# Interleaving of kept and recomputed chunks within each period, with new lags for the second-pass pipeline

A Trainium2 kernel in raw Bass, reviewed for correctness before it was run.

## The reference

~~~python
import numpy as np
import jax
import jax.numpy as jnp
def _softmax(x, axis=-1):
    return jax.nn.softmax(x, axis=axis)
def _gelu(x):
    return jax.nn.gelu(x, approximate=True)
def _silu(x):
    return jax.nn.silu(x)
def _sigmoid(x):
    return jax.nn.sigmoid(x)
def _layernorm(x, axis=-1, eps=1e-05):
    m = jnp.mean(x, axis=axis, keepdims=True)
    v = jnp.var(x, axis=axis, keepdims=True)
    return (x - m) / jnp.sqrt(v + eps)
def _scatter_add(tgt, idx, src, axis=0):
    return tgt.at[idx].add(src)
def _segment_sum(src, seg, n):
    return jax.ops.segment_sum(src, seg, n)
kernel_name = 'mk_adj_preln_d2_adj_r2_15b897'
def setup_inputs(seed: int=0):
    np.random.seed(seed)
    _w = jnp.asarray
    def _rec_inputs():
        import jax
        import jax.numpy as jnp
        _gk = jax.random.key(seed)
        x = -0.001547 + 1.001 * jax.random.normal(jax.random.fold_in(_gk, 1), (64, 128, 128), jnp.float32)
        _a = jax.random.bernoulli(jax.random.fold_in(_gk, 2), 0.125, (64, 128, 128))
        _a = jnp.logical_or(_a, jnp.swapaxes(_a, -1, -2))
        _a = jnp.logical_or(_a, jnp.eye(128, dtype=bool))
        adj = _a.astype(jnp.int32)
        return (x, adj)
    x, adj = _rec_inputs()
    def _L0_gnn_setup():
        import jax, jax.numpy as jnp
        import numpy as np
        EPS = 1e-05
        NEG = jnp.float32(-9000000000000000.0)
        def _leaky(z):
            return jnp.where(z >= 0, z, 0.01 * z)
        key = jax.random.key(seed)
        ks = jax.random.split(key, 12)
        B, N, d_in, d_hid, d_out = (4, 256, 128, 128, 128)
        d_mid = d_in // 2
        s = lambda fan: 1.0 / np.sqrt(fan)
        inp = {'x': jax.random.normal(ks[0], (B, N, d_in), dtype=jnp.float32), 'A_init': jax.random.randint(ks[1], (B, N, N), 0, 2, dtype=jnp.int32), 'W1': jax.random.normal(ks[2], (d_mid, d_in), dtype=jnp.float32) * s(d_in), 'b1': jnp.zeros((d_mid,), dtype=jnp.float32), 'g1': jnp.ones((d_mid,), dtype=jnp.float32), 'be1': jnp.zeros((d_mid,), dtype=jnp.float32), 'W2': jax.random.normal(ks[3], (1, d_mid), dtype=jnp.float32) * s(d_mid), 'b2': jnp.zeros((1,), dtype=jnp.float32), 'Wg': jax.random.normal(ks[4], (d_hid, d_in), dtype=jnp.float32) * s(d_in), 'bg': jnp.zeros((d_hid,), dtype=jnp.float32), 'gg': jnp.ones((d_hid,), dtype=jnp.float32), 'beg': jnp.zeros((d_hid,), dtype=jnp.float32), 'Wt': jax.random.normal(ks[5], (d_out, d_in + d_hid), dtype=jnp.float32) * s(d_in + d_hid), 'bt': jnp.zeros((d_out,), dtype=jnp.float32)}
        return inp
    _L0_gnn_all = _L0_gnn_setup()
    _L0_gnn_in = {k: v for k, v in _L0_gnn_all.items() if k in ('W1', 'b1', 'g1', 'be1', 'W2', 'b2', 'Wg', 'bg', 'gg', 'beg', 'Wt', 'bt')}
    del _L0_gnn_all
    def _L1_gnn_setup():
        import jax, jax.numpy as jnp
        import numpy as np
        B, N, F_IN, F_OUT = (8, 1024, 128, 128)
        ALPHA = 0.2
        NEG_INF = -9000000000000000.0
        key = jax.random.key(seed)
        k1, k2, k3, k4 = jax.random.split(key, 4)
        mag = 0.1
        inputs = jax.random.normal(k1, (B, N, F_IN), dtype=jnp.float32)
        adj = jax.random.randint(k2, (B, N, N), 0, 2, dtype=jnp.int32)
        W = jax.random.uniform(k3, (F_IN, F_OUT), dtype=jnp.float32, minval=-mag, maxval=mag)
        a = jax.random.uniform(k4, (2 * F_OUT, 1), dtype=jnp.float32, minval=-mag, maxval=mag)
        return {'inputs': inputs, 'adj': adj, 'W': W, 'a': a}
    _L1_gnn_all = _L1_gnn_setup()
    _L1_gnn_in = {k: v for k, v in _L1_gnn_all.items() if k in ('W', 'a')}
    del _L1_gnn_all
    return {'x': x, 'adj': adj, 'L0_gnn_W1': _L0_gnn_in['W1'], 'L0_gnn_b1': _L0_gnn_in['b1'], 'L0_gnn_g1': _L0_gnn_in['g1'], 'L0_gnn_be1': _L0_gnn_in['be1'], 'L0_gnn_W2': _L0_gnn_in['W2'], 'L0_gnn_b2': _L0_gnn_in['b2'], 'L0_gnn_Wg': _L0_gnn_in['Wg'], 'L0_gnn_bg': _L0_gnn_in['bg'], 'L0_gnn_gg': _L0_gnn_in['gg'], 'L0_gnn_beg': _L0_gnn_in['beg'], 'L0_gnn_Wt': _L0_gnn_in['Wt'], 'L0_gnn_bt': _L0_gnn_in['bt'], 'L1_gnn_W': _L1_gnn_in['W'], 'L1_gnn_a': _L1_gnn_in['a']}
def reference(x, adj, L0_gnn_W1, L0_gnn_b1, L0_gnn_g1, L0_gnn_be1, L0_gnn_W2, L0_gnn_b2, L0_gnn_Wg, L0_gnn_bg, L0_gnn_gg, L0_gnn_beg, L0_gnn_Wt, L0_gnn_bt, L1_gnn_W, L1_gnn_a):
    import jax
    import jax.numpy as jnp
    def _L0_gnn_ref(x, A_init, W1, b1, g1, be1, W2, b2, Wg, bg, gg, beg, Wt, bt):
        import jax, jax.numpy as jnp
        import numpy as np
        EPS = 1e-05
        NEG = jnp.float32(-9000000000000000.0)
        def _leaky(z):
            return jnp.where(z >= 0, z, 0.01 * z)
        D = jnp.abs(x[:, :, None, :] - x[:, None, :, :])
        h = jnp.einsum('bijc,oc->bijo', D, W1) + b1
        m = jnp.mean(h, axis=(0, 1, 2))
        v = jnp.mean((h - m) ** 2, axis=(0, 1, 2))
        h = (h - m) / jnp.sqrt(v + EPS) * g1 + be1
        h = _leaky(h)
        s = jnp.einsum('bijo,uo->biju', h, W2)[..., 0] + b2[0]
        s = jnp.where(A_init > 0, s, NEG)
        A = jax.nn.softmax(s, axis=-1)
        y = jnp.einsum('bij,bjc->bic', A, x)
        y = y @ Wg.T + bg
        mg = jnp.mean(y, axis=(0, 1))
        vg = jnp.mean((y - mg) ** 2, axis=(0, 1))
        y = (y - mg) / jnp.sqrt(vg + EPS) * gg + beg
        y = _leaky(y)
        out = jnp.concatenate([x, y], axis=2) @ Wt.T + bt
        return out
    def _L1_gnn_ref(inputs, adj, W, a):
        import jax, jax.numpy as jnp
        import numpy as np
        B, N, F_IN, F_OUT = (8, 1024, 128, 128)
        ALPHA = 0.2
        NEG_INF = -9000000000000000.0
        h = jnp.einsum('bnf,fo->bno', inputs, W)
        attn_self = h @ a[:F_OUT]
        attn_neigh = h @ a[F_OUT:]
        dense = attn_self + jnp.swapaxes(attn_neigh, 1, 2)
        dense = jnp.where(dense >= 0, dense, ALPHA * dense)
        attention = jnp.where(adj > 0, dense, NEG_INF)
        attention = jax.nn.softmax(attention, axis=1)
        h_prime = jnp.einsum('bnm,bmo->bno', attention, h)
        return jax.nn.elu(h_prime)
    h = jnp.maximum(_layernorm(x, axis=-1), 0.0)
    x = x + _L0_gnn_ref(h, adj, L0_gnn_W1, L0_gnn_b1, L0_gnn_g1, L0_gnn_be1, L0_gnn_W2, L0_gnn_b2, L0_gnn_Wg, L0_gnn_bg, L0_gnn_gg, L0_gnn_beg, L0_gnn_Wt, L0_gnn_bt)
    h = jnp.maximum(_layernorm(x, axis=-1), 0.0)
    x = x + _L1_gnn_ref(h, adj, L1_gnn_W, L1_gnn_a)
    return x
_drawn_inputs = setup_inputs
def setup_inputs(seed=0):
    import zlib
    import numpy as np
    out = dict(_drawn_inputs(seed))
    spreads = {'L0_gnn_b1': (0.0, 0.8),
     'L0_gnn_g1': (1.0, 0.2),
     'L0_gnn_be1': (0.0, 0.405),
     'L0_gnn_bg': (0.0, 0.8),
     'L0_gnn_gg': (1.0, 0.2),
     'L0_gnn_beg': (0.0, 0.1),
     'L0_gnn_bt': (0.0, 0.1)}
    factors = {}
    for name, (base, spread) in spreads.items():
        noise = np.random.default_rng([zlib.crc32(name.encode()), seed]).standard_normal(out[name].shape)
        drawn = base * np.exp(spread * noise) if base else spread * noise
        out[name] = jnp.asarray(drawn.astype(out[name].dtype))
    for name, factor in factors.items():
        out[name] = (out[name] * factor).astype(out[name].dtype)
    return out
~~~

## The kernel before

This version passed the check below.

Parts that the change does not touch are left out, as marked.

~~~python
from contextlib import ExitStack
import numpy as np
import concourse.bass as bass
from concourse import mybir
F32 = mybir.dt.float32
I32 = mybir.dt.int32
ALU = mybir.AluOpType
ACT = mybir.ActivationFunctionType
AX = mybir.AxisListType
B, N, C = 64, 128, 128
MID = 64
EPS = 1e-5
NEG = -9e15
SLOPE0, SLOPE1 = 0.01, 0.2
QUAD = 4
NQ = B // QUAD
PAIRS = float(B * N * N)
BLK = 8
NBLK = N // BLK
WIDE = 1024
BANK = 512
DIAG = 7
LAST = 8
CHUNKS = [[k, NBLK - 2 - k] for k in range(DIAG)] + [None, [DIAG]]
NCH = len(CHUNKS)
TILES = [2] * LAST + [1]
FLAT = sum(TILES) * BANK
PER = 2 * NCH
ROUNDS = 5
ROUND_END = [1, 3, 5, 7, 8]
SLOTS = 6
LAG = 2
KEEP = (0, 1, 2, 3, 4, 5)
KEPT = [k for k in range(PER) if k % NCH in KEEP]
PLAIN = [k for k in range(PER) if k % NCH not in KEEP]
NK, NP = len(KEPT), len(PLAIN)
PLAIN_SLOTS = NP // 2
ZRING = 4
LRING = 6
NR = 2 * ROUNDS
ROUND_ENDS = [e + NCH * c for c in range(2) for e in ROUND_END]
def strip(block):
    return BLK * (block + 1), N - BLK * (block + 1)
def two_layers(nc, x, adj, adj_t, w1, w1_tt, wg_t, wt1_t, wt2_t, l1_w, l1_wt, cols, bt_rows,
               ident_in, fold_in, half_in, out):
    flat = nc.dram_tensor("score_rows", [B, FLAT], F32, kind="Internal").ap()
    kept_dram = nc.dram_tensor("kept_products", [NQ, NK, 128, 2 * BANK], F32, kind="Internal").ap()
    x_n = x.rearrange("b n c -> n b c")
    out_n = out.rearrange("b n c -> n b c")
    adj_n = adj.rearrange("b i j -> i b j")
    adj_tn = adj_t.rearrange("b j i -> j b i")
    with ExitStack() as ctx:
        def sb(name, shape, dt=F32):
            return ctx.enter_context(nc.sbuf_tensor(name, shape, dt))
        def sem(name):
            return ctx.enter_context(nc.semaphore(name))
        w1_sb = sb("w1_sb", [MID, C])
        w1tt_sb = sb("w1tt_sb", [C, 2 * MID])
        wg_sb = sb("wg_sb", [C, C])
        wt1_sb = sb("wt1_sb", [C, C])
        wt2_sb = sb("wt2_sb", [C, C])
        l1w_sb = sb("l1w_sb", [C, C])
        l1wt_sb = sb("l1wt_sb", [C, C])
        col = sb("col", [128, 10])
        G1, BE1, B1, W2, BG, GG, BEG, A1, A2, B2 = (col[:, n:n + 1] for n in range(10))
        bt_sb = sb("bt_sb", [128, C])
        ident = sb("ident", [128, 128])
        fold = sb("fold", [128, 128])
        half = sb("half", [128, NBLK, BLK])
        minus_half = sb("minus_half", [128, 16])
        ones = sb("ones", [MID, 128])
        h_nat = sb("h_nat", [N, B, C])
        h_tr = sb("h_tr", [C, B, N])
        diff = [sb(f"diff{s}", [C, 2, WIDE]) for s in range(SLOTS)]
        relu_all = sb("relu_all", [128, SLOTS, WIDE])
        relu = [relu_all[:, s, :] for s in range(SLOTS)]
        kept = [sb(f"kept{s}", [128, 2 * BANK]) for s in range(ZRING)]
        loaded = kept + [diff[SLOTS - 1][:, g, :] for g in range(2)]
        ln = sb("ln", [128, 256])
        sum_d = sb("sum_d", [128, NQ * NP])
        sum_q = sb("sum_q", [128, NQ * NP])
        kept_st = relu_all[:, :, :].rearrange("p s x -> p (s x)")[:, 0:NQ * NK * 12]\
            .rearrange("p (n t s) -> p n t s", t=2, s=6)
        st = sb("st", [128, 32])
        w2_rows = sb("w2_rows", [128, 32])
        lin_rows = sb("lin_rows", [C, 2, 32])
        keep_rows = sb("keep_rows", [128, 32])
        w1a = sb("w1a", [C, 128])
        w2a = sb("w2a", [C, 128])
        s_row = [sb(f"s_row{p}", [128, ROUNDS, BANK]) for p in range(2)]
        s_up = sb("s_up", [N, QUAD, N])
        s_dg = sb("s_dg", [N, QUAD, BLK])
# ... lines 93 to 103 left out
        psum = ctx.enter_context(nc.psum_tensor("psum", [128, 8, BANK], F32))
# ... lines 105 to 126 left out
        kept_stored = [sem(f"kept_stored{s}") for s in range(ZRING)]
        kept_in = [sem(f"kept_in{s}") for s in range(LRING)]
        lin_done = sem("lin_done")
        relu_ready = sem("relu_ready")
# ... lines 131 to 170 left out
        def chunk_at(i, k):
            return i * PER + k
        def ln_sum(g):
            return ln[:, 16 * g:16 * g + 16]
# ... lines 175 to 188 left out
        def diff_place(phase, i, k):
            if phase == 0:
                return chunk_at(i, k), k % SLOTS
            p = PLAIN.index(k)
            return i * NP + p, p % PLAIN_SLOTS
        def rounds_before(i, k):
            back = 0
            if k < 0:
                k += PER
                back = 1
            return (i - back) * NR + next(n for n, e in enumerate(ROUND_ENDS) if k <= e) + 1
        def ended(i, k, lag, depth):
            m = k - lag
            if m >= 0:
                return [(i, ROUND_ENDS.index(m))] if m in ROUND_ENDS else []
            return [(i - 1, ROUND_ENDS.index(m + PER))] if depth > 0 and m + PER in ROUND_ENDS else []
        def att_steps(table, i, k, depth):
            found = []
            if k in table and depth > 0:
                found.append((table[k], i - 1))
            if k + PER in table and depth > 1:
                found.append((table[k + PER], i - 2))
            return found
        def att_rest(table):
            return [(table[p], NQ - 2) for p in sorted(table) if p >= PER] + [(table[p], NQ - 1) for p in sorted(table)]
        @block.sync
        def _(sp):
            for g in range(4):
                sp.dma_start(h_nat[:, 16 * g:16 * g + 16, :], x_n[:, 16 * g:16 * g + 16, :]).then_inc(x_in[g], 16)
            def store_rows(i, c):
                sp.wait_ge(row_ready, (i * 2 + c + 1) * ROUNDS)
                dst = flat[bass.ds(i * QUAD + 2 * c, 2), :]
                for q in range(4):
                    sp.dma_start(dst[:, 0:16 * BANK].rearrange("b (r q x) -> b r q x", q=4, x=BANK)[:, :, q, :],
                                 s_row[c][32 * q:32 * q + 2, 0:4, :]).then_inc(rows_stored[c], 16)
                sp.dma_start(dst[:, 16 * BANK:FLAT], s_row[c][0:2, 4, :]).then_inc(rows_stored[c], 16)
            def store_kept(i):
                for n in range(NK):
                    sp.wait_ge(prod_free, chunk_at(i, KEPT[n]) + 1)
                    sp.dma_start(kept_dram[bass.ds(i, 1), n, :, :].rearrange("a p x -> p (a x)"),
                                 kept[n % ZRING][:, :]).then_inc(kept_stored[n % ZRING], 16)
# ... lines 230 to 232 left out
            for z in range(ZRING):
                sp.wait_ge(kept_stored[z], NQ * NK // ZRING * 16)
            sp.wait_ge(kept_counted, NQ * NK)
            sp.wait_ge(prod_ready[0], NQ * PER)
            def load_kept(i, n, depth):
                if depth > 0 or n >= LRING:
                    back, m = (0, n - LRING) if n >= LRING else (1, n - LRING + NK)
                    sp.wait_ge(round_done, rounds_before(i - back, KEPT[m]))
                sp.dma_start(loaded[n % LRING][:, :],
                             kept_dram[bass.ds(i, 1), n, :, :].rearrange("a p x -> p (a x)"))\
                  .then_inc(kept_in[n % LRING], 16)
            def graphs(i, depth):
                for n in range(NK):
                    if n == 2 and depth > 0:
                        store_rows(i - 1, 0)
# ... lines 248 to 258 left out
        def _(pool):
            nc.gpsimd.memset(minus_half[:, :], -0.5)
            nc.gpsimd.memset(ones[:, :], 1.0)
            nc.gpsimd.memset(w2_rows[:, :], 0.0)
            nc.gpsimd.memset(keep_rows[:, :], 0.0)
            nc.gpsimd.memset(lin_rows[:, :, :], 0.0).then_inc(consts_set, 1)
            nc.gpsimd.memset(s_up[:, :, :], 0.0).then_inc(s_up_clear, 1)
# ... lines 266 to 271 left out
            def load_scores(i, first):
                for c in range(2):
                    pool.wait_ge(rows_stored[c], (i + 1) * 5 * 16)
                if not first:
                    pool.wait_ge(s_half_ready, i)
                else:
                    pool.wait_ge(s_up_clear, 1)
                src = flat[bass.ds(i * QUAD, QUAD), :]
                for k, blocks in enumerate(CHUNKS):
                    at = k * WIDE
                    if blocks is None:
                        pool.dma_start(s_dg[:, :, :], src[:, at:at + WIDE].rearrange("b (p j) -> p b j", j=BLK))\
                          .then_inc(s_in, 16)
# ... lines 285 to 297 left out
            def assemble(i):
# ... lines 299 to 301 left out
                nc.gpsimd.tensor_tensor(s_all[:, :, :].rearrange("p b (k j) -> p b k j", j=BLK),
                                        s_dg[:, :, :].unsqueeze(2).broadcast_to([N, QUAD, NBLK, BLK]),
                                        half[:, :, :].unsqueeze(1).broadcast_to([N, QUAD, NBLK, BLK]),
                                        ALU.mult).then_inc(diag_set, 1)
                pool.wait_ge(adj_in, (i + 1) * 16)
# ... lines 307 to 313 left out
            pool.wait_ge(weights_in, 16 * 12)
            load_graphs(0, True)
            load_scores(0, True)
            assemble(0)
            with pool.Fori(1, NQ) as i:
                load_graphs(i, False)
                load_scores(i, False)
                assemble(i)
            pool.wait_ge(bn2_var, 1)
# ... lines 323 to 325 left out
        def _(act):
# ... lines 327 to 339 left out
            def absolute(phase, i, k):
                n = WIDE if k % NCH != LAST else BANK
                at, slot = diff_place(phase, i, k)
                act.wait_ge(diff_ready[phase], at + 1)
                tile = diff[slot][:, :, 0:n]
                acc = sum_d[:, bass.ds(i * NP + PLAIN.index(k), 1)] if phase == 0 and k in PLAIN else None
                nc.scalar.activation(tile, tile, ACT.Abs, accum_out=acc).then_inc(abs_ready[phase], 1)
            def take(i, k, depth):
                t = TILES[k % NCH]
                act.wait_ge(prod_ready[0], chunk_at(i, k) + 1)
                tile = prod[k % 3][:, 0:t, :]
                if k in PLAIN:
                    nc.scalar.activation(tile, tile, ACT.Square, bias=sc(0),
                                         accum_out=sum_q[:, bass.ds(i * NP + PLAIN.index(k), 1)]).then_inc(prod_free, 1)
                    return
                n = KEPT.index(k)
                if depth > 0 or n >= ZRING:
                    act.wait_ge(kept_counted, i * NK + n - ZRING + 1)
                    act.wait_ge(kept_stored[n % ZRING], (i * (NK // ZRING) + n // ZRING) * 16)
                nc.scalar.copy(kept[n % ZRING][:, :], tile.rearrange("p a b -> p (a b)")).then_inc(prod_free, 1)
            def pass1_body(i, first):
                for k in range(PER):
                    absolute(0, i, k)
                    if k > 0:
                        if first and k - 1 == PLAIN[0]:
                            act.wait_ge(shift_ready, 1)
                        take(i, k - 1, 0 if first else 1)
                    elif not first:
                        take(i - 1, PER - 1, 1)
            pass1_body(0, True)
            with act.Fori(1, NQ) as i:
                pass1_body(i, False)
            take(NQ - 1, PER - 1, 1)
            def rectify(i, k, depth):
                t = TILES[k % NCH]
                if depth > 0 or k >= SLOTS:
                    act.wait_ge(round_done, rounds_before(i, k - SLOTS))
                if k in PLAIN:
                    p = PLAIN.index(k)
                    act.wait_ge(prod_ready[1], i * NP + p + 1)
                    src = prod[p % 2][:, 0:t, :].rearrange("p a b -> p (a b)")
                else:
                    n = KEPT.index(k)
                    act.wait_ge(kept_in[n % LRING], (i * (NK // LRING) + n // LRING + 1) * 16)
                    src = loaded[n % LRING][:, :]
                nc.scalar.activation(relu[k % SLOTS][:, 0:t * BANK], src, ACT.Relu, bias=sc(14), scale=sc(12))\
                  .then_inc(relu_ready, 1)
            def exps(i):
                act.wait_ge(s_shifted, i + 1)
                nc.scalar.activation(prob[:, :, :], s_all2[:, :, :], ACT.Exp).then_inc(exp_done, 1)
            def pass2_body(i, depth):
                for k in range(PER):
                    if k in PLAIN:
                        absolute(1, i, k)
                    if k > 0:
                        rectify(i, k - 1, depth)
                    elif depth > 0:
                        rectify(i - 1, PER - 1, depth - 1)
                    for step, j in att_steps({16: exps}, i, k, depth):
                        step(j)
            act.wait_ge(pass2_ready, 1)
            pass2_body(0, 0)
            pass2_body(1, 1)
            with act.Fori(2, NQ) as i:
                pass2_body(i, 2)
            rectify(NQ - 1, PER - 1, 2)
            exps(NQ - 1)
            act.wait_ge(bn2_ready, 1)
            final["scalar"](act, bag, h_nat, h_tr)
        @block.tensor
        def _(pe):
            pe.wait_ge(weights_in, 16 * 12)
            nc.tensor.matmul(psum[:, 0, 0:1], l1wt_sb[:, :], A1, start=True, stop=True)
            nc.tensor.matmul(psum[:, 0, 1:2], l1wt_sb[:, :], A2, start=True, stop=True).then_inc(wa_mm, 1)
            pe.wait_ge(wa_ready, 1)
            for g in range(4):
                pe.wait_ge(h_ready, g + 1)
                if g >= 2:
                    pe.wait_ge(h_tr_ready, g - 1)
                for b in range(16):
                    last = nc.tensor.transpose(tr_tile(g)[:, b // 4, 128 * (b % 4):128 * (b % 4) + 128],
                                               h_nat[:, 16 * g + b, :], ident[:, :])
                last.then_inc(turned, 1)
            pe.wait_ge(h_tr_ready, 4)
            def products(phase, i, k):
                at, slot = diff_place(phase, i, k)
                n = k % 3 if phase == 0 else PLAIN.index(k) % 2
                pe.wait_ge(abs_ready[phase], at + 1)
                for t in range(TILES[k % NCH]):
                    for g in range(2):
                        last = nc.tensor.matmul(prod[n][MID * g:MID * g + MID, t, :], w1tt_sb[:, 0:MID],
                                                diff[slot][:, g, t * BANK:t * BANK + BANK],
                                                start=True, stop=True)
                last.then_inc(prod_ready[phase], 1)
            def pass1_body(i, first):
                for k in range(PER):
                    if not (first and k < 3):
                        pe.wait_ge(prod_free, chunk_at(i, k) - 2)
                    products(0, i, k)
                    if first and k == PLAIN[0]:
                        nc.tensor.matmul(score[0][:, 0:1], w1tt_sb[:, :], sum_d[:, 0:1],
                                         start=True, stop=True).then_inc(shift_mm, 1)
            pass1_body(0, True)
            with pe.Fori(1, NQ) as i:
                pass1_body(i, False)
            pe.wait_ge(stat_sums, 1)
            nc.tensor.matmul(score[0][:, 1:2], w1tt_sb[:, :], sc(3), start=True, stop=False)
            nc.tensor.matmul(score[0][:, 1:2], fold[:, :], sc(22), start=False, stop=True)
            nc.tensor.matmul(score[0][:, 2:3], fold[:, :], sc(6), start=True, stop=True).then_inc(stat_mm, 1)
            pe.wait_ge(stat_lin, 1)
            nc.tensor.matmul(score[0][:, 3:4], w1_sb[:, :], st[0:MID, 16:17], start=True, stop=True)
            nc.tensor.matmul(score[0][:, 4:5], ones[:, :], st[0:MID, 17:18], start=True, stop=True).then_inc(stat_lin_mm, 1)
            pe.wait_ge(pass2_ready, 1)
            def parts(done):
                c, r = divmod(done, ROUNDS)
                return [(q, c * NCH + (4 * r + q) // 2, q % 2) for q in range(4 if r < ROUNDS - 1 else 1)]
            def slopes(i, done, depth):
                if depth > 0 or done >= 2:
                    pe.wait_ge(row_ready, i * NR + done - 1)
                bank = score[done % 2]
                tiles = parts(done)
                if tiles[0][1] in KEPT:
                    for q, k, t in tiles:
                        n = KEPT.index(k)
                        if t == 0:
                            pe.wait_ge(kept_in[n % LRING], (i * (NK // LRING) + n // LRING + 1) * 16)
                        last = nc.tensor.matmul(bank[32 * q:32 * q + 32, :], keep_rows[:, :],
                                                loaded[n % LRING][:, t * BANK:t * BANK + BANK], start=True, stop=False)
                else:
                    for g in range(2):
                        for q, k, t in tiles:
                            slot = diff_place(1, 0, k)[1]
                            last = nc.tensor.matmul(bank[32 * q:32 * q + 32, :], lin_rows[:, g, :],
                                                    diff[slot][:, g, t * BANK:t * BANK + BANK],
                                                    start=(g == 0), stop=False)
                last.then_inc(lin_done, 1)
            def scores(i, done):
                pe.wait_ge(relu_ready, chunk_at(i, ROUND_ENDS[done]) + 1)
                for q, k, t in parts(done):
                    last = nc.tensor.matmul(score[done % 2][32 * q:32 * q + 32, :], w2_rows[:, :],
                                            relu[k % SLOTS][:, t * BANK:t * BANK + BANK], start=False, stop=True)
                last.then_inc(round_done, 1)
            def att_sum(i):
                pe.wait_ge(s_half_ready, i + 1)
                for b in range(QUAD):
                    nc.tensor.matmul(att[0][:, b, :], ident[:, :], s_all[:, b, :], start=True, stop=False)
                    last = nc.tensor.matmul(att[0][:, b, :], s_all[:, b, :], ident[:, :], start=False, stop=True)
                last.then_inc(s_sum, 1)
            def att_turn(i):
                pe.wait_ge(prob_ready, i + 1)
                for b in range(QUAD):
                    last = nc.tensor.transpose(att[1][:, b, :], prob[:, b, :], ident[:, :])
                last.then_inc(prob_turned, 1)
            def att_mix(i):
                pe.wait_ge(prob_tr_ready, i + 1)
                pe.wait_ge(hq_in, (i + 1) * 16)
                for b in range(QUAD):
                    last = nc.tensor.matmul(att[0][:, b, :], h_q[:, b, :], prob_tr[:, b, :], start=True, stop=True)
                last.then_inc(mixed, 1)
            def att_out(i):
                pe.wait_ge(mix_ready, i + 1)
                nc.tensor.matmul(psum[:, 5, :], wg_sb[:, :], mix[:, :, :].rearrange("p b n -> p (b n)"),
                                 start=True, stop=True).then_inc(y_mm, 1)
            ATT = {13: att_sum, 18: att_turn, 20: att_mix, 22: att_out}
            def pass2_body(i, depth):
                for k in range(PER):
                    if k in PLAIN:
                        p = PLAIN.index(k)
                        if depth > 0 or p >= 2:
                            back, m = (0, p - 2) if p >= 2 else (1, p - 2 + NP)
                            pe.wait_ge(relu_ready, chunk_at(i - back, PLAIN[m]) + 1)
                        products(1, i, k)
                    for j, done in ended(i, k, LAG, depth):
                        scores(j, done)
                    for j, done in ended(i, k, 0, depth):
                        slopes(j, done, depth)
                    for step, j in att_steps(ATT, i, k, depth):
                        step(j)
            pass2_body(0, 0)
            pass2_body(1, 1)
            with pe.Fori(2, NQ) as i:
                pass2_body(i, 2)
            for k in range(LAG):
                for j, done in ended(NQ, k, LAG, 2):
                    scores(j, done)
            for step, j in att_rest(ATT):
                step(j)
            final["tensor"](pe, wt1_sb, wt2_sb, l1w_sb, w1a, w2a, ident)
        @block.vector
        def _(dve):
            count = [0]
            def ln_step(ins):
                count[0] += 1
                ins.then_inc(dve_ln, 1)
                return count[0]
            def centre(g):
                dve.wait_ge(x_in[g], 16)
                dve.wait_ge(dve_ln, ln_step(nc.vector.tensor_reduce(ln_sum(g), group(g), AX.X, ALU.add)))
                dve.wait_ge(dve_ln, ln_step(nc.vector.tensor_scalar(ln_sum(g), ln_sum(g), 1.0 / C, None, ALU.mult)))
                nc.vector.tensor_tensor(group(g), group(g), bcast(ln_sum(g), C), ALU.subtract).then_inc(centred, 1)
            def scale(g):
                dve.wait_ge(squared, g + 1)
                dve.wait_ge(dve_ln, ln_step(nc.vector.tensor_reduce(ln_sq(g), sq_tile(g), AX.X, ALU.add)))
                nc.vector.tensor_scalar(ln_var(g), ln_sq(g), 1.0 / C, EPS, ALU.mult, ALU.add).then_inc(var_ready, 1)
                dve.wait_ge(rstd_ready, g + 1)
                nc.vector.scalar_tensor_tensor(group(g), group(g), 0.0, bcast(ln_rstd(g), C), ALU.max, ALU.mult)\
                  .then_inc(h_ready, 1)
            dve.wait_ge(wa_mm, 1)
            dve.wait_ge(weights_in, 16 * 12)
            nc.vector.tensor_copy(w1a[:, :], psum[:, 0, 0:1].broadcast_to([C, 128]))
            nc.vector.tensor_copy(w2a[:, :], psum[:, 0, 1:2].broadcast_to([C, 128])).then_inc(wa_ready, 1)
            centre(0)
            for g in range(4):
                if g < 3:
                    centre(g + 1)
                scale(g)
            dve.wait_ge(h_tr_ready, 4)
            def differences(phase, i, k, depth):
                at, slot = diff_place(phase, i, k)
                if phase == 0 and (depth > 0 or k >= SLOTS):
                    dve.wait_ge(prod_ready[0], at - SLOTS + 1)
                elif phase == 1 and (depth > 0 or k >= NCH):
                    dve.wait_ge(lin_done, rounds_before(i, k - NCH))
                c, m = divmod(k, NCH)
                tile = diff[slot]
                two = h_tr[:, bass.ds(i * QUAD + 2 * c, 2), :]
                if CHUNKS[m] is None:
                    for g in range(2):
                        one = h_tr[:, bass.ds(i * QUAD + 2 * c + g, 1), :].rearrange("p a (k j) -> p (a k) j", j=BLK)
                        last = nc.vector.tensor_tensor(
                            tile[:, g, :].rearrange("p (k i j) -> p k i j", i=BLK, j=BLK),
                            one.unsqueeze(2).broadcast_to([C, NBLK, BLK, BLK]),
                            one.unsqueeze(3).broadcast_to([C, NBLK, BLK, BLK]), ALU.subtract)
                    last.then_inc(diff_ready[phase], 1)
                    return
                at = 0
                for blk in CHUNKS[m]:
                    j0, n = strip(blk)
                    last = nc.vector.tensor_tensor(
# ... lines 579 to 583 left out
            def count_kept(i, k):
                n = KEPT.index(k)
                dve.wait_ge(prod_free, chunk_at(i, k) + 1)
                for t in range(2):
                    last = nc.vector.bn_stats(kept_st[:, bass.ds(i * NK + n, 1), t, :].rearrange("p a s -> p (a s)"),
                                              kept[n % ZRING][:, t * BANK:t * BANK + BANK])
                last.then_inc(kept_counted, 1)
            def pass1_body(i, first):
                for k in range(PER):
                    differences(0, i, k, 0 if first else 1)
                    if k - 3 in KEPT:
                        count_kept(i, k - 3)
                    if first and k == PLAIN[0] + 2:
                        dve.wait_ge(shift_mm, 1)
                        nc.vector.tensor_scalar(sc(0), score[0][:, 0:1], -0.5 / WIDE, None, ALU.mult)\
                          .then_inc(shift_ready, 1)
            pass1_body(0, True)
            with dve.Fori(1, NQ) as i:
                pass1_body(i, False)
            done = [0]
            def then(ins):
                done[0] += 1
                ins.then_inc(stat, 1)
                dve.wait_ge(stat, done[0])
            dve.wait_ge(prod_free, NQ * PER)
            dve.wait_ge(kept_counted, NQ * NK)
            v_d = sum_d[:, :].rearrange("p (q k) -> p q k", k=NP // 2)[:, :, PLAIN.index(DIAG)]
            v_q = sum_q[:, :].rearrange("p (q k) -> p q k", k=NP // 2)[:, :, PLAIN.index(DIAG)]
            nc.vector.tensor_reduce(sc(1), sum_d[:, :], AX.X, ALU.add)
            nc.vector.tensor_reduce(sc(2), v_d, AX.X, ALU.add)
# ... lines 614 to 616 left out
            then(nc.vector.scalar_tensor_tensor(sc(6), sc(4), 2.0, sc(5), ALU.mult, ALU.subtract))
            kept_n = float(2 * NQ * NK * 2 * BANK)
            then(nc.vector.bn_aggr(st[:, 20:22], kept_st[:, :, :, :].rearrange("p n t s -> p (n t s)")))
            nc.vector.tensor_scalar(sc(22), sc(20), kept_n, None, ALU.mult)
            then(nc.vector.tensor_tensor(sc(23), sc(20), sc(0), ALU.add))
            then(nc.vector.tensor_tensor(sc(23), sc(23), sc(23), ALU.mult))
            then(nc.vector.tensor_tensor(sc(23), sc(23), sc(21), ALU.add))
            nc.vector.scalar_tensor_tensor(sc(6), sc(23), kept_n, sc(6), ALU.mult, ALU.add).then_inc(stat_sums, 1)
            dve.wait_ge(stat_mm, 1)
            then(nc.vector.tensor_scalar(sc(7), score[0][:, 1:2], 1.0 / PAIRS, None, ALU.mult))
            then(nc.vector.tensor_tensor(sc(8), sc(7), sc(0), ALU.add))
            then(nc.vector.tensor_tensor(sc(9), sc(8), sc(8), ALU.mult))
            then(nc.vector.scalar_tensor_tensor(sc(9), score[0][:, 2:3], 1.0 / PAIRS, sc(9), ALU.mult, ALU.subtract))
            nc.vector.tensor_scalar(sc(10), sc(9), EPS, None, ALU.add).then_inc(stat_var, 1)
            dve.wait_ge(stat_rstd, 1)
            then(nc.vector.tensor_tensor(sc(12), sc(11), G1, ALU.mult))
# ... lines 633 to 635 left out
            then(nc.vector.tensor_tensor(sc(14), sc(14), BE1, ALU.add))
            then(nc.vector.tensor_scalar(sc(15), W2, SLOPE0, None, ALU.mult))
            then(nc.vector.tensor_tensor(sc(16), sc(15), sc(12), ALU.mult))
            nc.vector.tensor_tensor(sc(17), sc(15), sc(14), ALU.mult).then_inc(stat_lin, 1)
            for g in range(2):
                part = slice(MID * g, MID * g + MID)
                nc.vector.tensor_scalar(w2_rows[part, g:g + 1], col[part, 3:4], 1.0 - SLOPE0, None, ALU.mult)
                nc.vector.tensor_copy(keep_rows[part, g:g + 1], st[part, 16:17])
            dve.wait_ge(stat_lin_mm, 1)
            for g in range(2):
                nc.vector.tensor_copy(lin_rows[:, g, g:g + 1], score[0][:, 3:4])
            nc.vector.tensor_tensor(sc(18), score[0][:, 4:5], B2, ALU.add).then_inc(pass2_ready, 1)
            dve.wait_ge(pass2_ready, 1)
            def evacuate(i, done, depth):
                c, r = divmod(done, ROUNDS)
                dve.wait_ge(round_done, i * NR + done + 1)
                if depth > 0:
                    dve.wait_ge(rows_stored[c], i * 80)
                p = 128 if r < ROUNDS - 1 else 32
                nc.vector.tensor_copy(s_row[c][0:p, r, :], score[done % 2][0:p, :]).then_inc(row_ready, 1)
            def link(i, n, ins):
                ins.then_inc(dve_att, 1)
# ... lines 658 to 679 left out
            def att_y(i):
                dve.wait_ge(y_mm, i + 1)
                y = h_nat[:, bass.ds(i * QUAD, QUAD), :]
                link(i, 4, nc.vector.tensor_scalar(y, att[1], BG, None, ALU.add))
                nc.vector.bn_stats(bst[:, bass.ds(i, 1), :].rearrange("p a s -> p (a s)"),
                                   y.rearrange("p b n -> p (b n)")).then_inc(y_ready, 1)
            ATT = {17: att_scores, 20: att_norm, 22: att_copy, 24: att_mix, 26: att_y}
            AHEAD = 3
            def pass2_body(i, depth):
                for k in range(PER):
                    if k in PLAIN:
                        differences(1, i, k, depth)
                    for j, done in ended(i, k, LAG + AHEAD, depth):
                        evacuate(j, done, depth if k >= LAG + AHEAD else depth - 1)
                    for step, j in att_steps(ATT, i, k, depth):
                        step(j)
            pass2_body(0, 0)
            pass2_body(1, 1)
            with dve.Fori(2, NQ) as i:
                pass2_body(i, 2)
            for k in range(LAG + AHEAD):
                for j, done in ended(NQ, k, LAG + AHEAD, 2):
                    evacuate(j, done, 2)
            for step, j in att_rest(ATT):
                step(j)
# ... lines 705 to 708 left out
            then2(1, nc.vector.bn_aggr(bag[:, 0:2], bst[:, :, :].rearrange("p q s -> p (q s)")))
            nc.vector.tensor_scalar(bag[:, 2:3], bag[:, 1:2], EPS, None, ALU.add).then_inc(bn2_var, 1)
            dve.wait_ge(bn2_rstd, 1)
            then2(2, nc.vector.tensor_tensor(bag[:, 4:5], bag[:, 3:4], GG, ALU.mult))
# ... lines 713 to 715 left out
def final_tiles(nc, sb, sem, diff, relu, psum):
    NS = 4
    NI = B // (4 * NS)
    store = [t[:, n // 2, BANK * (n % 2):BANK * (n % 2) + BANK] for t in diff for n in range(4)] + \
            [t[:, BANK * n:BANK * n + BANK] for t in relu for n in range(2)]
    store = [t.rearrange("p (b n) -> p b n", b=4) for t in store]
    X, H, Y, CEN, SQ, X1, HT = (store[NS * n:NS * n + NS] for n in range(7))
    H2T, MASK, DEN, HWN, MIN, OUT = (store[NS * n:NS * n + NS] for n in range(6))
    adjt = [t.bitcast(I32) for t in store[NS * 6:NS * 7]]
    small = sb("small", [128, NS, 6, 4])
    bank = [[psum[:, 2 * q + n, :].rearrange("p (b n) -> p b n", b=4) for n in range(2)] for q in range(NS)]
    x_in2, h_in2, x1_kept, h2_kept, h2_in, adjt_in, out_stored = (
        [sem(f"{n}{q}") for q in range(NS)]
# ... lines 729 to 799 left out
    def scalar(act, bag, h_nat, h_tr):
        def body_a(i, first):
# ... lines 802 to 809 left out
            for q in range(NS):
                act.wait_ge(h2_turned, at(i, q))
                if not first:
                    act.wait_ge(h2_kept[q], i * 16)
                nc.scalar.copy(HT[q], bank[q][1]).then_inc(h2t_ready, 1)
            for q in range(NS):
                act.wait_ge(h2t_ready, at(i, q))
                act.dma_start(h_tr[:, graphs(i, q), :], HT[q]).then_inc(h2_kept[q], 16)
        def body_b(i, first):
            for q in range(NS):
                act.wait_ge(den_mm, at(i, q))
                if not first:
                    act.wait_ge(att_mm, at(i - 1, q))
                nc.scalar.mul(DEN[q], bank[q][0], SLOPE1).then_inc(den_low, 1)
            for q in range(NS):
                act.wait_ge(shifted, at(i, q))
                nc.scalar.activation(DEN[q], DEN[q], ACT.Exp).then_inc(expd, 1)
            for q in range(NS):
                act.wait_ge(att_mm, at(i, q))
                if not first:
                    act.wait_ge(out_ready, at(i - 1, q))
                nc.scalar.activation(MIN[q], bank[q][1], ACT.Relu, scale=-1.0).then_inc(neg_ready, 1)
            for q in range(NS):
                act.wait_ge(neg_ready, at(i, q))
# ... lines 834 to 838 left out
        loop(act, body_b)
    def tensor(pe, wt1, wt2, l1w, w1a, w2a, ident):
        def body_a(i, first):
            for q in range(NS):
# ... lines 843 to 879 left out
    def vector(dve, h_nat, bn2_ready):
        LINKS_A, LINKS_B = 3, 5
        def body_a(i, first):
# ... lines 883 to 889 left out
            for q in range(NS):
# ... lines 891 to 895 left out
                dve.wait_ge(x_bt, at(i, q))
                nc.vector.tensor_tensor(x1, bank[q][0], X[q], ALU.add).then_inc(x1_ready, 1)
                dve.wait_ge(x1_ready, at(i, q))
                link(nc.vector.tensor_reduce(sm[:, 0, :], x1, AX.X, ALU.add))
# ... lines 900 to 910 left out
        def body_b(i, first):
# ... lines 912 to 926 left out
            for q in range(NS):
# ... lines 928 to 931 left out
                dve.wait_ge(hw_mm, at(i, q))
                nc.vector.tensor_tensor(HWN[q], bank[q][1], bc(sm[:, 2, :]), ALU.mult).then_inc(hwn_ready, 1)
            for q in range(NS):
                dve.wait_ge(neg_exp, at(i, q))
                if not first:
                    dve.wait_ge(out_stored[q], i * 16)
                nc.vector.scalar_tensor_tensor(OUT[q], bank[q][1], 0.0, MIN[q], ALU.max, ALU.add).then_inc(elu_ready, 1)
            for q in range(NS):
                dve.wait_ge(elu_ready, at(i, q))
# ... lines 941 to 950 left out
def kernel(**inputs):
# ... lines 952 to 974 left out
    aps = [nc.dram_tensor(k, v.shape, mybir.dt.from_np(v.dtype), kind="ExternalInput").ap() for k, v in arrays.items()]
    out = nc.dram_tensor("out", (B, N, C), F32, kind="ExternalOutput").ap()
# ... lines 977 to 980 left out
~~~

## The change

The chunks whose first-pass products are stored to DRAM are spread through each nine-chunk half, so that recomputed chunks fall at positions 2, 5 and 8 instead of all at the end. The diagonal chunk moves to position 5 so that it stays among the recomputed ones. In pass 2 a score round may now mix kept and recomputed tiles, so `slopes` chooses its operands per tile. Rectification runs two chunks behind, slopes one and scores three, which should even out the load on the engines and hide latency.

~~~diff
--- before.py
+++ after.py
@@ -18,20 +18,23 @@
 BLK = 8
 NBLK = N // BLK
 WIDE = 1024
 BANK = 512
-DIAG = 7
+DIAG = 5
 LAST = 8
-CHUNKS = [[k, NBLK - 2 - k] for k in range(DIAG)] + [None, [DIAG]]
+CHUNKS = [[k, NBLK - 2 - k] for k in range(7)] + [[7]]
+CHUNKS.insert(DIAG, None)
 NCH = len(CHUNKS)
 TILES = [2] * LAST + [1]
 FLAT = sum(TILES) * BANK
 PER = 2 * NCH
 ROUNDS = 5
 ROUND_END = [1, 3, 5, 7, 8]
 SLOTS = 6
-LAG = 2
-KEEP = (0, 1, 2, 3, 4, 5)
+RECT = 2
+LAG1 = 1
+LAG = 3
+KEEP = (0, 1, 3, 4, 6, 7)
 KEPT = [k for k in range(PER) if k % NCH in KEEP]
 PLAIN = [k for k in range(PER) if k % NCH not in KEEP]
 NK, NP = len(KEPT), len(PLAIN)
 PLAIN_SLOTS = NP // 2
@@ -390,20 +393,21 @@
             def pass2_body(i, depth):
                 for k in range(PER):
                     if k in PLAIN:
                         absolute(1, i, k)
-                    if k > 0:
-                        rectify(i, k - 1, depth)
+                    if k >= RECT:
+                        rectify(i, k - RECT, depth)
                     elif depth > 0:
-                        rectify(i - 1, PER - 1, depth - 1)
+                        rectify(i - 1, k - RECT + PER, depth - 1)
                     for step, j in att_steps({16: exps}, i, k, depth):
                         step(j)
             act.wait_ge(pass2_ready, 1)
             pass2_body(0, 0)
             pass2_body(1, 1)
             with act.Fori(2, NQ) as i:
                 pass2_body(i, 2)
-            rectify(NQ - 1, PER - 1, 2)
+            for k in range(PER - RECT, PER):
+                rectify(NQ - 1, k, 2)
             exps(NQ - 1)
             act.wait_ge(bn2_ready, 1)
             final["scalar"](act, bag, h_nat, h_tr)
         @block.tensor
@@ -457,22 +461,22 @@
                 if depth > 0 or done >= 2:
                     pe.wait_ge(row_ready, i * NR + done - 1)
                 bank = score[done % 2]
                 tiles = parts(done)
-                if tiles[0][1] in KEPT:
+                for g in range(2):
                     for q, k, t in tiles:
-                        n = KEPT.index(k)
-                        if t == 0:
-                            pe.wait_ge(kept_in[n % LRING], (i * (NK // LRING) + n // LRING + 1) * 16)
-                        last = nc.tensor.matmul(bank[32 * q:32 * q + 32, :], keep_rows[:, :],
-                                                loaded[n % LRING][:, t * BANK:t * BANK + BANK], start=True, stop=False)
-                else:
-                    for g in range(2):
-                        for q, k, t in tiles:
+                        if k in PLAIN:
                             slot = diff_place(1, 0, k)[1]
                             last = nc.tensor.matmul(bank[32 * q:32 * q + 32, :], lin_rows[:, g, :],
                                                     diff[slot][:, g, t * BANK:t * BANK + BANK],
                                                     start=(g == 0), stop=False)
+                        elif g == 0:
+                            n = KEPT.index(k)
+                            if t == 0:
+                                pe.wait_ge(kept_in[n % LRING], (i * (NK // LRING) + n // LRING + 1) * 16)
+                            last = nc.tensor.matmul(bank[32 * q:32 * q + 32, :], keep_rows[:, :],
+                                                    loaded[n % LRING][:, t * BANK:t * BANK + BANK],
+                                                    start=True, stop=False)
                 last.then_inc(lin_done, 1)
             def scores(i, done):
                 pe.wait_ge(relu_ready, chunk_at(i, ROUND_ENDS[done]) + 1)
                 for q, k, t in parts(done):
@@ -510,9 +514,9 @@
                             pe.wait_ge(relu_ready, chunk_at(i - back, PLAIN[m]) + 1)
                         products(1, i, k)
                     for j, done in ended(i, k, LAG, depth):
                         scores(j, done)
-                    for j, done in ended(i, k, 0, depth):
+                    for j, done in ended(i, k, LAG1, depth):
                         slopes(j, done, depth)
                     for step, j in att_steps(ATT, i, k, depth):
                         step(j)
             pass2_body(0, 0)
@@ -521,8 +525,11 @@
                 pass2_body(i, 2)
             for k in range(LAG):
                 for j, done in ended(NQ, k, LAG, 2):
                     scores(j, done)
+                if k < LAG1:
+                    for j, done in ended(NQ, k, LAG1, 2):
+                        slopes(j, done, 2)
             for step, j in att_rest(ATT):
                 step(j)
             final["tensor"](pe, wt1_sb, wt2_sb, l1w_sb, w1a, w2a, ident)
         @block.vector
~~~

## The check

The check is the build for the chip, then a run in the instruction-level simulator with its race detector on. The run must end, and the outputs must be finite and agree with the reference within bounds. The ways it can end:

A. it passes
B. a data race: two accesses to the same memory (SBUF, PSUM or DRAM) that nothing orders, a PSUM bank conflict among them
C. a semaphore race: a wait that different increments can meet, or an increment or clear that is not ordered with a wait and can change what the wait sees
D. deadlock or hang: instructions wait on each other for ever, whether the build finds the cycle, the simulator stops, or the run times out
E. NaN or inf turns up in an output or on the way
F. wrong values: finite, but they differ from the reference by more than the check allows
G. a read of memory that was never written or still holds another tile's data, or an access out of bounds
H. the build refuses the kernel: no space, an operand or instruction that the hardware rules do not allow, or a check of the builder such as low-precision accumulation
I. the chip stops the program with an error

## The review, before the run

**Derived constants.** `CHUNKS` becomes [0,14], [1,13], [2,12], [3,11], [4,10], None, [5,9], [6,8], [7]. Every pair still fills 1024 columns, and block 7 still fills 512. `KEPT` is 0,1,3,4,6,7,9,10,12,13,15,16 and `PLAIN` is 2,5,8,11,14,17, so NK=12 and NP=6 are unchanged. `PLAIN.index(DIAG)` is 1 as before, so `v_d` and `v_q` pick the right columns. `load_scores` finds the diagonal by `blocks is None`, so its offset moves with it.

**Shift, pass 1.** `PLAIN[0]` is now 2.
- ACT waits for `shift_ready` before take(2), after abs 3.
- PE issues the shift matmul after products(2), which needs only abs 2.
- DVE reaches `k == PLAIN[0] + 2` at step 4, after count_kept(1), which needs take 1. There is no cycle.
- Chunk 2 is full width, so `-0.5 / WIDE` still holds.

**Counting kept chunks, pass 1 (least trusted).** DVE runs `for k in range(PER)` with `if k - 3 in KEPT: count_kept(i, k - 3)`. The largest `k - 3` is 14. The old `KEPT` ended at 14, so all twelve were counted. The new one contains 15 and 16, which would need steps 18 and 19. No carry into the next trip and no tail exists, and the change leaves this loop alone. `kept_counted` therefore rises by 10 per trip, not 12.

ACT's `take` waits for `kept_counted` at `i * NK + n - ZRING + 1`, that is 12i + n − 3. Before take(i, n), DVE can have counted at most 10i + min(n, 10).
- Trip 0: only n ≥ 4 waits, and the largest wait is 8. It passes.
- Trip 1: n=0 needs 9 and n=1 needs 10, with 10 present. n=2 needs 11, which the first count of trip 1 supplies. n=11 needs 20, met by the tenth count of trip 1. It passes.
- Trip 2: n=0 needs 21, and the total is 20. The next count is count_kept(2, 0), which waits for `prod_free` ≥ 37. That increment comes from take(2, 0) itself.

ACT and DVE then wait on each other. PE runs out of `abs_ready`, and SP's `store_kept(2)` also waits for `prod_free` 37. Even without this cycle, SP's wait `kept_counted, NQ * NK` asks for 192 and would see 160. Behind that, `bn_aggr` would read columns of `kept_st` that were never written.

**Races before the stop.** Slot reuse in `kept` up to trip 1 stays ordered. The slots of n=10 and n=11 have no DVE reader, and their stores are covered by `kept_stored`, with three stores per slot per trip. Product banks (`prod_free`) and diff slots (`prod_ready[0]`) keep their old distances. The shift matmul uses a score bank after PE's `h_tr_ready` wait. Nothing here fails earlier.

**Pass 2, not reached.**
- Mixed rounds in `slopes` put each tile in its own 32-partition quadrant. By the Trainium skill's PSUM page, a starting matmul clears bits only in its bank and the quadrants it writes, so mixing is sound.
- `last` is always set, because g=0 issues at least one matmul.
- `slopes` for a round ending at e runs at step e+1. The evacuation two rounds back sits at DVE step e+2 or e+3, whose difference waits reach only much older rounds.
- The scores of that older round are issued before step e+1, so no cycle appears.
- ACT's tail covers chunks 16 and 17. PE's tail loop covers the last slopes (k=0) and scores (k=2).

**Build.** No new shapes or allocations appear, and all Python indices stay in range.

Chances: A 2%, B 2%, C 1%, D 92%, E 1%, F 1%, G 1%, H 0%, I 0%.
Forecast: D.

## The result

The version deadlocked.

~~~text
DeadlockException: Deadlock detected!
simulate(): machine quiescent with 22 timeline(s) still parked — deadlock:
  core 0 I-2028: parked on DeviceAcquire { device: Engine { engine: PE, component: WAIT_STAGE }, role: OTHER, parts: DeviceParts { mask: 65535, mode: 0 } }
  core 0 I-2028: parked on SemWait { wait: SyncWait { sync_type: semaphore, id: 118, ant_name: Some("abs_ready1"), wait_mode: sem_ge_reg, wait_value: None, wait_reg: Some("PE_tmp_2025") }, receive_overhead_ns: 29 }
  core 0 I-2029: parked on DeviceAcquire { device: Engine { engine: PE, component: WAIT_STAGE }, role: OTHER, parts: DeviceParts { mask: 65535, mode: 0 } }
  core 0 I-2030: parked on DeviceAcquire { device: Engine { engine: PE, component: WAIT_STAGE }, role: OTHER, parts: DeviceParts { mask: 65535, mode: 0 } }
  core 0 I-2031: parked on DeviceAcquire { device: Engine { engine: PE, component: WAIT_STAGE }, role: OTHER, parts: DeviceParts { mask: 65535, mode: 0 } }
  core 0 I-2034: parked on DeviceAcquire { device: Engine { engine: PE, component: WAIT_STAGE }, role: OTHER, parts: DeviceParts { mask: 65535, mode: 0 } }
  core 0 I-4606: parked on SemWait { wait: SyncWait { sync_type: semaphore, id: 122, ant_name: Some("prod_free"), wait_mode: sem_ge_reg, wait_value: None, wait_reg: Some("SP_tmp_87") }, receive_overhead_ns: 0 }
  core 0 I-4696: parked on SemWait { wait: SyncWait { sync_type: semaphore, id: 123, ant_name: Some("kept_counted"), wait_mode: sem_ge_reg, wait_value: None, wait_reg: Some("Activation_tmp_1100") }, receive_overhead_ns: 4 }
  core 0 I-4742: parked on SemWait { wait: SyncWait { sync_type: semaphore, id: 122, ant_name: Some("prod_free"), wait_mode: sem_ge_reg, wait_value: None, wait_reg: Some("DVE_tmp_3301") }, receive_overhead_ns: 11 }
  core 0 I-741: parked on SemWait { wait: SyncWait { sync_type: semaphore, id: 141, ant_name: Some("stat_var"), wait_mode: sem_ge_imm, wait_value: Some(1), wait_reg: None }, receive_overhead_ns: 35 }
  core 0 I-743: parked on DeviceAcquire { device: Engine { engine: Pool, component: WAIT_STAGE }, role: OTHER, parts: DeviceParts { mask: 65535, mode: 0 } }
  Core 0: ACT waits for DVE, DVE waits for ACT.
  The program has branches, so an instruction said to be still to come may never run.
  Core 0: ACT is stuck at I-4696 (FusedRegOps, just before kernel.py:362): kept_counted (Sem123) is 20 and must be >= 21. DVE I-3313 (BNStats, kernel.py:595) adds 1 on each pass of its loop, and DVE is stuck in that loop at I-4742; 9 more instructions would add to it.
[cut]
~~~

## The repair

A later version passed the same check. Against the failing version:

~~~diff
--- before.py
+++ after.py
@@ -594,25 +594,30 @@
                 for t in range(2):
                     last = nc.vector.bn_stats(kept_st[:, bass.ds(i * NK + n, 1), t, :].rearrange("p a s -> p (a s)"),
                                               kept[n % ZRING][:, t * BANK:t * BANK + BANK])
                 last.then_inc(kept_counted, 1)
             def pass1_body(i, first):
                 for k in range(PER):
                     differences(0, i, k, 0 if first else 1)
                     if k - 3 in KEPT:
                         count_kept(i, k - 3)
+                    elif k - 3 + PER in KEPT and not first:
+                        count_kept(i - 1, k - 3 + PER)
                     if first and k == PLAIN[0] + 2:
                         dve.wait_ge(shift_mm, 1)
                         nc.vector.tensor_scalar(sc(0), score[0][:, 0:1], -0.5 / WIDE, None, ALU.mult)\
                           .then_inc(shift_ready, 1)
             pass1_body(0, True)
             with dve.Fori(1, NQ) as i:
                 pass1_body(i, False)
+            for k in range(PER - 3, PER):
+                if k in KEPT:
+                    count_kept(NQ - 1, k)
             done = [0]
             def then(ins):
                 done[0] += 1
                 ins.then_inc(stat, 1)
                 dve.wait_ge(stat, done[0])
             dve.wait_ge(prod_free, NQ * PER)
             dve.wait_ge(kept_counted, NQ * NK)
             v_d = sum_d[:, :].rearrange("p (q k) -> p q k", k=NP // 2)[:, :, PLAIN.index(DIAG)]
             v_q = sum_q[:, :].rearrange("p (q k) -> p q k", k=NP // 2)[:, :, PLAIN.index(DIAG)]
~~~

## Which parts matter

Each of these was run through the same check:

- only the part of the repair at lines 603 to 603 (from `if first and k == PLAIN[0] + 2:`) of the failing version: deadlocked, as before
- only the part of the repair at lines 610 to 610 (from `done = [0]`) of the failing version: deadlocked, as before

## Why

**The fault.** The change sets `KEEP = (0, 1, 3, 4, 6, 7)`. With `PER` = 18 this makes `KEPT` 0, 1, 3, 4, 6, 7, 9, 10, 12, 13, 15, 16. DVE's pass-1 loop is unchanged. It runs `for k in range(PER):` and counts a kept chunk only under `if k - 3 in KEPT:`, so it reaches chunks up to 14. The old `KEPT` ended at 14 and fitted exactly. Chunks 15 and 16 are now never counted, and `kept_counted` rises by 10 a trip while every wait on it in the lines shown assumes `NK` = 12.

**The stuck value.** ACT's `take` waits for `i * NK + n - ZRING + 1`, which is 12i + n − 3. The message says the count is 20 and must reach 21. With n at most 11, 21 means i = 2, n = 0. Two trips of 10 give the 20.

**Code order at the stop.**
- ACT, trip 2: step 0 does `absolute(0, i, k)` for chunk 36 and takes chunk 35. Step 1 does abs for chunk 37, then enters take(2, 0). The `kept_counted` wait there comes before the copy that increments `prod_free`. `prod_free` is 36.
- DVE, trip 2: steps 0 to 2 count nothing. Step 3 issues its differences, then `count_kept(2, 0)` waits for `prod_free` ≥ 37, ahead of its `bn_stats` and the increment of `kept_counted`.

So ACT waits for DVE's next count, and DVE waits for the very take in which ACT stands. The tool's "ACT waits for DVE, DVE waits for ACT" is this pair.

**The other parked engines follow.** PE at products(0, 2, 2) needs `abs_ready` ≥ 39 and 38 have been issued. The printed name `abs_ready1` is set in lines left out, but PE cannot be in pass 2, because `pass2_ready` comes from DVE after its statistics. SP's `prod_free` wait fits `store_kept(2)`, which needs 37. The `stat_var` waiter stands behind DVE.

**The repair.**
- The `elif k - 3 + PER in KEPT and not first:` branch counts the previous trip's chunk 15 at step 0 and chunk 16 at step 1. When trip 2 starts the count is 10 + 2 + 10 = 22, so ACT's 21 is met. Each later wait of n needs only the kept chunk four places back.
- The tail loop `for k in range(PER - 3, PER):` counts chunks 15 and 16 of the last trip, which no later trip can do.

Neither part suffices alone, as the runs show. The tail alone deadlocked, since DVE stops in trip 2 and never reaches it. The branch alone also deadlocked. By arithmetic it gives 15 × 12 + 10 = 190, short of the 192 in `dve.wait_ge(kept_counted, NQ * NK)` and in SP's matching wait. No later DVE line shown raises the semaphore. The message of that run is not printed, so its stopping place is inferred.

This is a cure rather than a silencing. The missing calls also do the `bn_stats` that fill `kept_st`. `bn_aggr` then reads all of it, and `kept_n` counts all 12 chunks of every trip. Merely lowering the waits would leave those columns without statistics (not run).

Both parts of the repair are needed, and no line of it does anything else. Pass 2's new lags and mixed rounds are untouched by it, and they passed the check once pass 1 could finish.

## On a chip

It would hang on a chip too: the two waits are in the program and neither increment can come, and the Trainium skill's page on debugging hangs lists an unsatisfiable set of semaphore waits as a cause of a hang. No chip run is shown.

## The review in hindsight

The forecast was right, and the run agrees with it to the number: count 20, need 21, ACT in take(2, 0), DVE waiting on `prod_free`.

The deciding step was comparing the reach of an unchanged loop with a changed list: "The largest `k - 3` is 14. The old `KEPT` ended at 14". The review then did not stop at the missing total of 192. It worked ACT's 12i + n − 3 against 10 counts a trip, and so found that trips 0 and 1 pass and trip 2 does not. It also noticed that both a carry into the next trip and a tail were absent, and the repair adds exactly these two.

Its view of pass 2 could not be tested by the failing run. The repaired version, which leaves pass 2 as changed, passed. No real flaw shows.

## What to carry to other kernels

When a change moves members of a list, check every loop that visits the list at an offset: a body that handles `k - d` inside one period silently drops the last d positions unless they are handled elsewhere, for example carried into the next trip and finished after the last. Multiply increments per trip by trips and compare with each wait, both inside the loop and after it. A shortfall of two a trip was hidden by the ring's slack of four until the third trip, so tracing the waits of one or two trips would not have met the stall. A carry and a tail belong together; here either one alone still deadlocked.
